# Rotary tables made resident and loaded early; first query group summed on the vector engine; first attention block reordered on scalar and vector engines

A Trainium2 kernel in raw Bass, reviewed for correctness before it was run.

## The reference

~~~python
import numpy as np
import jax
import jax.numpy as jnp
def _softmax(x, axis=-1):
    return jax.nn.softmax(x, axis=axis)
def _gelu(x):
    return jax.nn.gelu(x, approximate=True)
def _silu(x):
    return jax.nn.silu(x)
def _sigmoid(x):
    return jax.nn.sigmoid(x)
def _layernorm(x, axis=-1, eps=1e-05):
    m = jnp.mean(x, axis=axis, keepdims=True)
    v = jnp.var(x, axis=axis, keepdims=True)
    return (x - m) / jnp.sqrt(v + eps)
def _scatter_add(tgt, idx, src, axis=0):
    return tgt.at[idx].add(src)
def _segment_sum(src, seg, n):
    return jax.ops.segment_sum(src, seg, n)
kernel_name = 'mk_prb_d1_jaxref_r8_3fcf5b'
def setup_inputs(seed: int=0):
    np.random.seed(seed)
    _w = jnp.asarray
    def _L0_attn_setup():
        import math
        import jax, jax.numpy as jnp
        import numpy as np
        NUM_HEADS = 32
        NUM_KV_HEADS = 8
        HEAD_DIM = 128
        HIDDEN = 512
        ROPE_THETA = 500000.0
        ROPE_FACTOR = 8.0
        HIGH_FF = 4.0
        LOW_FF = 1.0
        ORIG_MAX_POS = 1024
        def _llama3_inv_freq():
            inv = 1.0 / ROPE_THETA ** (np.arange(0, HEAD_DIM, 2, dtype=np.float32) / HEAD_DIM)
            wavelen = 2.0 * np.pi / inv
            low_wl = ORIG_MAX_POS / LOW_FF
            high_wl = ORIG_MAX_POS / HIGH_FF
            inv_scaled = np.where(wavelen > low_wl, inv / ROPE_FACTOR, inv)
            smooth = (ORIG_MAX_POS / wavelen - LOW_FF) / (HIGH_FF - LOW_FF)
            smoothed = (1.0 - smooth) / ROPE_FACTOR * inv + smooth * inv
            is_medium = (wavelen <= low_wl) & (wavelen >= high_wl)
            return jnp.asarray(np.where(is_medium, smoothed, inv_scaled), dtype=jnp.float32)
        def _rotate_half(x):
            h = x.shape[-1] // 2
            return jnp.concatenate([-x[..., h:], x[..., :h]], axis=-1)
        key = jax.random.key(seed)
        ks = jax.random.split(key, 5)
        s = 0.02
        return {'x': jax.random.normal(ks[0], (1, 256, HIDDEN), dtype=jnp.float32), 'Wq': jax.random.normal(ks[1], (NUM_HEADS * HEAD_DIM, HIDDEN), dtype=jnp.float32) * s, 'Wk': jax.random.normal(ks[2], (NUM_KV_HEADS * HEAD_DIM, HIDDEN), dtype=jnp.float32) * s, 'Wv': jax.random.normal(ks[3], (NUM_KV_HEADS * HEAD_DIM, HIDDEN), dtype=jnp.float32) * s, 'Wo': jax.random.normal(ks[4], (HIDDEN, NUM_HEADS * HEAD_DIM), dtype=jnp.float32) * s}
    _L0_attn_in = _L0_attn_setup()
    def _L0_ffn_setup():
        import jax, jax.numpy as jnp
        import numpy as np
        DIM = 512
        INTER = 128
        E = 16
        GROUPS = 4
        LIM = 2
        K = 2
        SHARED_INTER = 2 * INTER
        SCALE = 1.0
        key = jax.random.key(seed)
        ks = jax.random.split(key, 16)
        def n(k, shape, s=0.02):
            return jax.random.normal(k, shape, jnp.float32) * s
        return {'x': jax.random.normal(ks[0], (1, 256, DIM), jnp.float32), 'router_w': n(ks[1], (DIM, E)), 'router_b': n(ks[2], (E,)), 'router_bias': n(ks[3], (E,), 1.0), 'ew1': n(ks[4], (E, DIM, INTER)), 'eb1': n(ks[5], (E, INTER)), 'ew2': n(ks[6], (E, DIM, INTER)), 'eb2': n(ks[7], (E, INTER)), 'ew3': n(ks[8], (E, INTER, DIM)), 'eb3': n(ks[9], (E, DIM)), 'sw1': n(ks[10], (DIM, SHARED_INTER)), 'sb1': n(ks[11], (SHARED_INTER,)), 'sw2': n(ks[12], (DIM, SHARED_INTER)), 'sb2': n(ks[13], (SHARED_INTER,)), 'sw3': n(ks[14], (SHARED_INTER, DIM)), 'sb3': n(ks[15], (DIM,))}
    _L0_ffn_in = _L0_ffn_setup()
    _d = {'L0_attn_x': _L0_attn_in['x'], 'L0_attn_Wq': _L0_attn_in['Wq'], 'L0_attn_Wk': _L0_attn_in['Wk'], 'L0_attn_Wv': _L0_attn_in['Wv'], 'L0_attn_Wo': _L0_attn_in['Wo'], 'L0_ffn_router_w': _L0_ffn_in['router_w'], 'L0_ffn_router_b': _L0_ffn_in['router_b'], 'L0_ffn_router_bias': _L0_ffn_in['router_bias'], 'L0_ffn_ew1': _L0_ffn_in['ew1'], 'L0_ffn_eb1': _L0_ffn_in['eb1'], 'L0_ffn_ew2': _L0_ffn_in['ew2'], 'L0_ffn_eb2': _L0_ffn_in['eb2'], 'L0_ffn_ew3': _L0_ffn_in['ew3'], 'L0_ffn_eb3': _L0_ffn_in['eb3'], 'L0_ffn_sw1': _L0_ffn_in['sw1'], 'L0_ffn_sb1': _L0_ffn_in['sb1'], 'L0_ffn_sw2': _L0_ffn_in['sw2'], 'L0_ffn_sb2': _L0_ffn_in['sb2'], 'L0_ffn_sw3': _L0_ffn_in['sw3'], 'L0_ffn_sb3': _L0_ffn_in['sb3']}
    _x0 = _d['L0_attn_x']
    _d['L0_attn_x'] = jax.random.normal(jax.random.fold_in(jax.random.key(seed), 1), (2, 512, 512), dtype=_x0.dtype)
    del _x0
    return _d
def reference(L0_attn_x, L0_attn_Wq, L0_attn_Wk, L0_attn_Wv, L0_attn_Wo, L0_ffn_router_w, L0_ffn_router_b, L0_ffn_router_bias, L0_ffn_ew1, L0_ffn_eb1, L0_ffn_ew2, L0_ffn_eb2, L0_ffn_ew3, L0_ffn_eb3, L0_ffn_sw1, L0_ffn_sb1, L0_ffn_sw2, L0_ffn_sb2, L0_ffn_sw3, L0_ffn_sb3):
    def _L0_attn_ref(x, Wq, Wk, Wv, Wo):
        import math
        import jax, jax.numpy as jnp
        import numpy as np
        NUM_HEADS = 32
        NUM_KV_HEADS = 8
        HEAD_DIM = 128
        HIDDEN = 512
        ROPE_THETA = 500000.0
        ROPE_FACTOR = 8.0
        HIGH_FF = 4.0
        LOW_FF = 1.0
        ORIG_MAX_POS = 1024
        def _llama3_inv_freq():
            inv = 1.0 / ROPE_THETA ** (np.arange(0, HEAD_DIM, 2, dtype=np.float32) / HEAD_DIM)
            wavelen = 2.0 * np.pi / inv
            low_wl = ORIG_MAX_POS / LOW_FF
            high_wl = ORIG_MAX_POS / HIGH_FF
            inv_scaled = np.where(wavelen > low_wl, inv / ROPE_FACTOR, inv)
            smooth = (ORIG_MAX_POS / wavelen - LOW_FF) / (HIGH_FF - LOW_FF)
            smoothed = (1.0 - smooth) / ROPE_FACTOR * inv + smooth * inv
            is_medium = (wavelen <= low_wl) & (wavelen >= high_wl)
            return jnp.asarray(np.where(is_medium, smoothed, inv_scaled), dtype=jnp.float32)
        def _rotate_half(x):
            h = x.shape[-1] // 2
            return jnp.concatenate([-x[..., h:], x[..., :h]], axis=-1)
        B, T, _ = x.shape
        G = NUM_HEADS // NUM_KV_HEADS
        q = jnp.einsum('bth,oh->bto', x, Wq).reshape(B, T, NUM_HEADS, HEAD_DIM).transpose(0, 2, 1, 3)
        k = jnp.einsum('bth,oh->bto', x, Wk).reshape(B, T, NUM_KV_HEADS, HEAD_DIM).transpose(0, 2, 1, 3)
        v = jnp.einsum('bth,oh->bto', x, Wv).reshape(B, T, NUM_KV_HEADS, HEAD_DIM).transpose(0, 2, 1, 3)
        inv_freq = _llama3_inv_freq()
        pos = jnp.arange(T, dtype=jnp.float32)
        freqs = pos[:, None] * inv_freq[None, :]
        emb = jnp.concatenate([freqs, freqs], axis=-1)
        cos, sin = (jnp.cos(emb), jnp.sin(emb))
        q = q * cos + _rotate_half(q) * sin
        k = k * cos + _rotate_half(k) * sin
        qg = q.reshape(B, NUM_KV_HEADS, G, T, HEAD_DIM)
        scale = 1.0 / math.sqrt(HEAD_DIM)
        scores = jnp.einsum('bkgtd,bksd->bkgts', qg, k) * scale
        causal = jnp.tril(jnp.ones((T, T), dtype=bool))
        scores = jnp.where(causal, scores, -jnp.inf)
        attn = jax.nn.softmax(scores, axis=-1)
        out = jnp.einsum('bkgts,bksd->bkgtd', attn, v)
        out = out.reshape(B, NUM_HEADS, T, HEAD_DIM).transpose(0, 2, 1, 3).reshape(B, T, NUM_HEADS * HEAD_DIM)
        return jnp.einsum('bto,ho->bth', out, Wo)
    def _L0_ffn_ref(x, router_w, router_b, router_bias, ew1, eb1, ew2, eb2, ew3, eb3, sw1, sb1, sw2, sb2, sw3, sb3):
        import jax, jax.numpy as jnp
        import numpy as np
        DIM = 512
        INTER = 128
        E = 16
        GROUPS = 4
        LIM = 2
        K = 2
        SHARED_INTER = 2 * INTER
        SCALE = 1.0
        shape = x.shape
        xt = x.reshape(-1, DIM)
        T = xt.shape[0]
        logits = xt @ router_w + router_b
        scores = jax.nn.softmax(logits.astype(jnp.float32), axis=-1) + router_bias
        g = scores.reshape(T, GROUPS, E // GROUPS)
        _, gidx = jax.lax.top_k(g.max(axis=-1), LIM)
        keep = jnp.zeros((T, GROUPS), bool).at[jnp.arange(T)[:, None], gidx].set(True)
        masked = jnp.where(keep[:, :, None], g, -jnp.inf).reshape(T, E)
        _, idx = jax.lax.top_k(masked, K)
        vals = (jnp.take_along_axis(scores, idx, axis=1) * SCALE).astype(x.dtype)
        gate = jnp.zeros((T, E), x.dtype).at[jnp.arange(T)[:, None], idx].add(vals)
        def step(y, p):
            w1, b1, w2, b2, w3, b3, ge = p
            h = jax.nn.silu(xt @ w1 + b1) * (xt @ w2 + b2)
            return (y + ge[:, None] * (h @ w3 + b3), None)
        y, _ = jax.lax.scan(step, jnp.zeros_like(xt), (ew1, eb1, ew2, eb2, ew3, eb3, gate.T))
        z = jax.nn.silu(xt @ sw1 + sb1) * (xt @ sw2 + sb2) @ sw3 + sb3
        return (y + z).reshape(shape)
    x = L0_attn_x
    xn = _layernorm(x, axis=-1)
    x = x + _L0_attn_ref(xn, L0_attn_Wq, L0_attn_Wk, L0_attn_Wv, L0_attn_Wo) + _L0_ffn_ref(xn, L0_ffn_router_w, L0_ffn_router_b, L0_ffn_router_bias, L0_ffn_ew1, L0_ffn_eb1, L0_ffn_ew2, L0_ffn_eb2, L0_ffn_ew3, L0_ffn_eb3, L0_ffn_sw1, L0_ffn_sb1, L0_ffn_sw2, L0_ffn_sb2, L0_ffn_sw3, L0_ffn_sb3)
    return x
_drawn_inputs = setup_inputs
def setup_inputs(seed=0):
    import zlib
    import numpy as np
    out = dict(_drawn_inputs(seed))
    spreads = {}
    factors = {'L0_attn_Wq': 4.271,
     'L0_attn_Wk': 4.181,
     'L0_ffn_router_w': 8.0,
     'L0_ffn_router_b': 184.084,
     'L0_ffn_eb1': 8.0,
     'L0_ffn_eb2': 8.0,
     'L0_ffn_sb1': 36.075,
     'L0_ffn_sb2': 34.934,
     'L0_ffn_sb3': 2.862}
    for name, (base, spread) in spreads.items():
        noise = np.random.default_rng([zlib.crc32(name.encode()), seed]).standard_normal(out[name].shape)
        drawn = base * np.exp(spread * noise) if base else spread * noise
        out[name] = jnp.asarray(drawn.astype(out[name].dtype))
    for name, factor in factors.items():
        out[name] = (out[name] * factor).astype(out[name].dtype)
    return out
~~~

## The kernel before

This version passed the check below.

Parts that the change does not touch are left out, as marked.

~~~python
from contextlib import ExitStack
import numpy as np
import concourse.bass as bass
from concourse import mybir
F32 = mybir.dt.float32
F32R = mybir.dt.float32r
BF16 = mybir.dt.bfloat16
ALU = mybir.AluOpType
ACT = mybir.ActivationFunctionType
AX_X = mybir.AxisListType.X
P = 128
B, T, D = 2, 512, 512
TB = T // P
NB = B * TB
HC = D // P
HEADS, KV = 32, 8
G = HEADS // KV
E, GROUPS, TOPG, TOPK = 16, 4, 2, 2
EG = E // GROUPS
SLOTS = E + 2
PAIRS = SLOTS // 2
EPS = 1e-5
BIG = 3.0e38
MASKED = -1.0e38
TR_BANKS, ROUTE_BANK, GATE_BANKS = (5, 6), 7, (4, 5)
LT_BANKS = (3, 4)
UP_BANKS, LIN_BANKS, DOWN_BANKS = (0, 1), (2, 3), (4, 5, 6, 7)
B3_BANKS = UP_BANKS + LIN_BANKS
S_BANKS, PROJ_BANK, OUT_BANK, PT_BANKS, OT_BANK = (0, 1, 2), 3, 4, (5, 6), 7
FIRST_Q_BANKS, FIRST_KV_BANKS, FIRST_KT_BANK = (0, 1, 4, 5), (2, 3), 6
SHARE = [((0, 1), (2, 3)), ((0, 1), (2, 3)), ((0,), (1,), (2,), (3,)), ((0,), (1,), (2,), (3,))]
HALVES = [((0,), (1,)), ((0,), (1,)), ((0, 1), (2, 3)), ((0, 1), (2, 3))]
USES = 12
USE0 = [0, 2, 4, 8]
TRS = 10
TR0 = [0, 1, 3, 6]
Q_SLOT, Q_ORDER = (4, 0, 1, 3), (1, 2, 5, 6)
K_SLOT, K_ORDER, V_SLOT, V_ORDER = 2, 3, 4, 4
def wait_count(eng, sem, value):
    if not isinstance(value, int) or value > 0:
        eng.wait_ge(sem, value)
def count(per_step, g, b, k):
    return (2 * per_step) * g + (per_step * b + k)
def block_before(g, b, i, n=1):
    i -= n
    return (g, b, i) if i >= 0 else (g, 0, i + TB) if b else (g - 1, 1, i + TB)
def build(nc, x, wq, wk, wv, wo, experts, eb3, router_w, router_b, router_bias,
          q_cos, q_sin, k_rot, out):
    gate_rows = nc.dram_tensor("gate_rows", (E, B * T), F32).ap()
    xt = x.rearrange("(n p) d -> n p d", p=P)
    ot = out.rearrange("(n p) d -> n p d", p=P)
    with ExitStack() as ctx:
        def sb(name, shape, dt=F32, stack=ctx):
            return stack.enter_context(nc.sbuf_tensor(name, shape, dt))
        def sem(name):
            return ctx.enter_context(nc.semaphore(name))
        y = sb("y", [P, NB, D])
        xT_hi = sb("xT_hi", [P, HC, B * T], F32R)
        xT_lo = sb("xT_lo", [P, HC, B * T], F32R)
        ident = sb("ident", [P, P])
        ident16 = sb("ident16", [P, P], BF16)
        causal = sb("causal", [P, P], BF16)
        bank = [ctx.enter_context(nc.psum_tensor(f"bank{i}", [P, 512], F32)) for i in range(8)]
        raw = sb("raw", [P, 5, D])
        wq_hi = sb("wq_hi", [P, G, D], F32R)
        wq_lo = sb("wq_lo", [P, G, D], F32R)
        wkv_hi = sb("wkv_hi", [P, HC, 2, P], F32R)
        wkv_lo = sb("wkv_lo", [P, HC, 2, P], F32R)
        early = ExitStack()
        with ExitStack() as stage1:
            xn = sb("xn", [P, NB, D], stack=stage1)
        h_hi = sb("h_hi", [P, 2, B, T], F32R, early)
        h_lo = sb("h_lo", [P, 2, B, T], F32R, early)
        stats = sb("stats", [P, NB, 6], stack=early)
        mv = sb("mv", [P, NB, 2], stack=early)
        lnt = sb("lnt", [P, 4, NB], stack=early)
        rw = sb("rw", [P, HC, E], stack=early)
        rw_hi = sb("rw_hi", [P, HC, E], F32R, early)
        rw_lo = sb("rw_lo", [P, HC, E], F32R, early)
        rb = sb("rb", [P, 2, E], stack=early)
# ... lines 81 to 84 left out
        grp = sb("grp", [P, 3, NB, GROUPS], stack=early)
        beat = sb("beat", [P, 2, NB, E, E], stack=early)
        before = sb("before", [P, E, E], stack=early)
        gates = sb("gates", [P, NB, P], stack=early)
        gT = sb("gT", [P, B * T], stack=early)
        gT_hi = sb("gT_hi", [P, B * T], F32R, early)
        gT_lo = sb("gT_lo", [P, B * T], F32R, early)
        b3 = sb("b3", [P, D], stack=early)
        b3_hi = sb("b3_hi", [P, D], F32R, early)
        b3_lo = sb("b3_lo", [P, D], F32R, early)
        eraw = sb("eraw", [P, 2, 3 * D + 2], stack=early)
        ew_hi = sb("ew_hi", [P, 2, 3, D], F32R, early)
        ew_lo = sb("ew_lo", [P, 2, 3, D], F32R, early)
        ebias = sb("ebias", [P, 2, 2], stack=early)
        gate = sb("gate", [P, 2, B * T], stack=early)
        act_out = sb("act_out", [P, 2, T], stack=early)
        hid = sb("hid", [P, 2, T], stack=early)
        early.close()
        qc = sb("qc", [P, T])
        qs = sb("qs", [P, T])
        kr = sb("kr", [P, TB, 3, 64])
        wo_hi = sb("wo_hi", [P, G, D], F32R)
        wo_lo = sb("wo_lo", [P, G, D], F32R)
        q_hi = sb("q_hi", [P, B, G, T], F32R)
        q_lo = sb("q_lo", [P, B, G, T], F32R)
        kT_hi = sb("kT_hi", [P, B, T], F32R)
        kT_lo = sb("kT_lo", [P, B, T], F32R)
        v_hi = sb("v_hi", [P, B, TB, P], F32R)
        v_lo = sb("v_lo", [P, B, TB, P], F32R)
        rot = sb("rot", [P, 3, T])
        krot = sb("krot", [P, 2, 2, P])
        ksum = sb("ksum", [P, TB, P])
        prob = sb("prob", [P, 2, G, T])
        pT_hi = sb("pT_hi", [P, 2, G * P], F32R)
        pT_lo = sb("pT_lo", [P, 2, G * P], F32R)
        oT_hi = sb("oT_hi", [P, 2, G, P], F32R)
        oT_lo = sb("oT_lo", [P, 2, G, P], F32R)
        nmax = sb("nmax", [P, TB * G])
        psum_row = sb("psum_row", [P, TB * G])
# ... lines 124 to 139 left out
        up_psum, silu_ok, lin_ok, h_ok = sem("up_psum"), sem("silu_ok"), sem("lin_ok"), sem("h_ok")
        h_hi_ok, h_split, down_psum, down_added = sem("h_hi_ok"), sem("h_split"), sem("down_psum"), sem("down_added")
        tables_in = sem("tables_in")
        raw_in = [sem(f"raw_in{s}") for s in range(5)]
        w_hi_ok, w_split, wo_hi_ok, wo_split = sem("w_hi_ok"), sem("w_split"), sem("wo_hi_ok"), sem("wo_split")
        q_psum, q_turned, q_summed, q_hi_ok, q_split = (sem(n) for n in ("q_psum", "q_turned", "q_summed", "q_hi_ok", "q_split"))
        kv_psum, k_turned, k_summed, v_hi_ok, v_split = (sem(n) for n in ("kv_psum", "k_turned", "k_summed", "v_hi_ok", "v_split"))
        kT_psum, kT_hi_ok, kT_split = sem("kT_psum"), sem("kT_hi_ok"), sem("kT_split")
# ... lines 148 to 153 left out
        EXPERTS_DONE = NB * PAIRS
        @block.sync
        def _(sp):
            def load(slot, src):
                sp.dma_start(raw[:, slot, :], src).then_inc(raw_in[slot], 16)
            for n in range(NB):
                sp.dma_start(y[:, n, :], xt[n]).then_inc(x_in[n], 16)
            sp.dma_start(rw[:, :, :], router_w.rearrange("(c p) e -> p c e", p=P)).then_inc(small_in, 16)
            sp.dma_start(rb[:, 0, :], router_b.partition_broadcast(P)).then_inc(small_in, 16)
            sp.dma_start(rb[:, 1, :], router_bias.partition_broadcast(P)).then_inc(small_in, 16)
            sp.wait_ge(b3_zero, 1)
            sp.dma_start(b3[0:E + 1, :], eb3).then_inc(small_in, 16)
            for s in range(2):
                sp.dma_start(eraw[:, s, :], experts[s]).then_inc(eraw_in[s], 16)
            sp.wait_ge(gT_copied, 1)
            sp.dma_start(gate_rows, gT[0:E, :]).then_inc(gate_stored, 16)
            sp.wait_ge(gate_stored, 16)
            for h in range(G):
                load(Q_SLOT[h], wq[h])
            load(K_SLOT, wk[0])
            with sp.Fori(1, PAIRS) as q:
                for s in range(2):
                    sp.wait_ge(ew_split, 6 * q + (s - 1))
                    sp.dma_start(eraw[:, s, :], experts[bass.ds(2 * q + s, 1), :, :].rearrange("a p n -> (a p) n"))\
                      .then_inc(eraw_in[s], 16)
                for s in range(2):
                    sp.wait_ge(lin_ok, 4 * q + (s - 1))
                    sp.dma_start(gate[:, s, :], gate_rows[bass.ds(2 * q + (s - 2), 1), :].partition_broadcast(P)
                                 .rearrange("p a t -> p (a t)")).then_inc(gate_in[s], 16)
            sp.wait_ge(w_split, 1)
            load(V_SLOT, wv[0])
            sp.wait_ge(down_psum, EXPERTS_DONE)
            sp.dma_start(qc[:, :], q_cos).then_inc(tables_in, 16)
            sp.dma_start(qs[:, :], q_sin).then_inc(tables_in, 16)
            sp.dma_start(kr[:, :, :, :], k_rot).then_inc(tables_in, 16)
            def key_head(g, more):
                def row(t, n):
                    return t[bass.ds(n, 1), :, :].rearrange("a p n -> (a p) n")
                for c, order in enumerate((Q_ORDER[1], Q_ORDER[2], K_ORDER, Q_ORDER[3])):
                    sp.wait_ge(w_split, 6 * g + order)
                    load(c, row(wo, G * g + c))
                if more:
                    sp.wait_ge(w_split, 6 * g + V_ORDER)
                    load(Q_SLOT[0], row(wq, G * g + G))
                    sp.wait_ge(wo_split, 4 * g + 1)
                    load(Q_SLOT[1], row(wq, G * g + (G + 1)))
                    sp.wait_ge(wo_split, 4 * g + 3)
                    load(Q_SLOT[2], row(wq, G * g + (G + 2)))
                    load(K_SLOT, row(wk, g + 1))
                    sp.wait_ge(wo_split, 4 * g + 4)
                    load(Q_SLOT[3], row(wq, G * g + (G + 3)))
                    sp.wait_ge(w_split, 6 * g + (6 + Q_ORDER[0]))
                    load(V_SLOT, row(wv, g + 1))
# ... lines 207 to 214 left out
        def _(pool):
# ... lines 216 to 232 left out
            def expert_weights(q):
# ... lines 234 to 243 left out
                for s in range(2):
                    wait_count(pool, down_psum, 8 * q)
                    pool.sem_inc(pool_free, 1)
                    split(ew_hi[:, s, 2, :], ew_lo[:, s, 2, :], eraw[:, s, 2 * D:3 * D],
                          ew_hi_ok, ew_split, 6 * q + (5 + s))
            expert_weights(0)
            with pool.Fori(1, PAIRS) as q:
                expert_weights(q)
            def add_q(g, b, h):
                pool.wait_ge(q_turned, count(4, g, b, h + 1))
                wait_count(pool, q_split, count(4, g, b, h))
                nc.gpsimd.tensor_tensor(rot[:, 2, :], rot[:, 0, :], rot[:, 1, :], ALU.add).then_inc(q_summed, 1)
            def add_k(g, b, i):
                pool.wait_ge(k_turned, count(2, g, b, i + 1))
                nc.gpsimd.tensor_tensor(ksum[:, 2 * i:2 * i + 2, :], krot[:, 0], krot[:, 1], ALU.add)\
                    .then_inc(k_summed, 1)
            def split_q(g, h, used):
# ... lines 261 to 267 left out
                pool.wait_ge(raw_in[slot], 32 * g + (16, 32)[kv])
                pool.sem_inc(pool_free, 1)
                src = raw[:, slot, :].rearrange("p (c o) -> p c o", c=HC)
                split(wkv_hi[:, :, kv, :], wkv_lo[:, :, kv, :], src, w_hi_ok, w_split, 6 * g + order)
            def normalise(g, b, i):
                pool.wait_ge(rsum_ok, count(4, g, b, i + 1))
                pool.sem_inc(pool_free, 1)
                for h in range(G):
                    row = prob[:, i % 2, h, 0:P * (i + 1)]
                    last = nc.gpsimd.tensor_scalar(row, row, rsum[:, G * i + h:G * i + h + 1], 1.0, ALU.mult, ALU.mult)
                last.then_inc(prob_ok, 1)
            split_q(0, 0, 0)
            split_q(0, 1, 0)
            split_kv(0, 0, 0)
            split_kv(0, 1, 0)
            split_q(0, 2, 0)
            split_q(0, 3, 0)
            add_k(0, 0, 0)
            add_q(0, 0, 0)
            add_k(0, 0, 1)
            add_q(0, 0, 1)
            add_q(0, 0, 2)
            add_q(0, 0, 3)
            def step(g, b, more):
                ng, nb = (g, 1) if b == 0 else (g + 1, 0)
                feeds = more or b == 0
                for i in range(TB):
                    if feeds and i:
                        add_q(ng, nb, i - 1)
                    normalise(g, b, i)
                    if feeds and i < 2:
                        add_k(ng, nb, i)
                    if feeds and i == TB - 1:
                        add_q(ng, nb, i)
                    if more:
                        if (b, i) == (0, 1):
                            split_q(g + 1, 0, count(4, g, 1, 1))
                        if (b, i) == (0, 2):
                            split_q(g + 1, 1, count(4, g, 1, 2))
                            split_kv(g + 1, 0, count(2, g, 1, 2))
                        if (b, i) == (0, 3):
# ... lines 309 to 318 left out
        def _(act):
# ... lines 320 to 348 left out
            with act.Fori(1, PAIRS) as q:
                pair(q)
            def hi_q(g, b, h):
                act.wait_ge(q_summed, count(4, g, b, h + 1))
                nc.scalar.activation(q_hi[:, b, h, :], rot[:, 2, :], ACT.Copy).then_inc(q_hi_ok, 1)
            def hi_v(g, b, i, at=PROJ_BANK):
                act.wait_ge(k_turned, count(2, g, b, i + 1))
                if i == 0:
                    wait_count(act, pv_done, count(TRS, g, b, TR0[TB - 1] + 2 - 2 * TRS))
                src = bank[at].rearrange("p (n k o) -> p n k o", n=2, k=2)[:, :, 1, :]
                nc.scalar.activation(v_hi[:, b, 2 * i:2 * i + 2, :], src, ACT.Copy).then_inc(v_hi_ok, 1)
            def hi_kT(g, b, at=PROJ_BANK):
                act.wait_ge(kT_psum, count(1, g, b, 1))
                nc.scalar.activation(kT_hi[:, b, :], bank[at][:, :], ACT.Copy).then_inc(kT_hi_ok, 1)
            def exps(g, b, i, m):
                use = USE0[i] + m
                act.wait_ge(max_ok, count(USES, g, b, use + 1))
# ... lines 366 to 371 left out
            def hi_oT(pg, pb, pi):
                act.wait_ge(pv_done, count(TRS, pg, pb, TR0[pi] + pi + 1))
                wait_count(act, o_psum, count(4 * G, pg, pb, G * (pi - 1)))
                nc.scalar.activation(oT_hi[:, pi % 2], bank[OT_BANK].rearrange("p (h t) -> p h t", h=G), ACT.Copy)\
                    .then_inc(oT_hi_ok, 1)
            def hi_pT(g, b, n):
                act.wait_ge(pT_psum, count(TRS, g, b, n + 1))
                wait_count(act, pv_done, count(TRS, g, b, n - 1))
                nc.scalar.activation(pT_hi[:, n % 2, :], bank[PT_BANKS[n % 2]][:, :], ACT.Copy).then_inc(pT_hi_ok, 1)
            hi_v(0, 0, 0, FIRST_KV_BANKS[0])
            hi_v(0, 0, 1, FIRST_KV_BANKS[1])
            hi_q(0, 0, 0)
            hi_q(0, 0, 1)
            hi_kT(0, 0, FIRST_KT_BANK)
            hi_q(0, 0, 2)
            hi_q(0, 0, 3)
            def hi_wo(g, c):
                if not isinstance(g, int) or g > 0:
                    act.wait_ge(o_psum, 32 * g + (c - 3))
                act.wait_ge(raw_in[c], 32 * g + 32)
                nc.scalar.activation(wo_hi[:, c, :], raw[:, c, :], ACT.Copy).then_inc(wo_hi_ok, 1)
            def slot(g, b, i, more, begun):
                following = (g, 1) if b == 0 else (g + 1, 0)
                feeds = more or b == 0
                last = block_before(g, b, i)
                values = [last[:2] + (TR0[last[2]] + j,) for j in range(last[2] + 1)] if begun else []
                if i == 0:
                    if begun:
                        hi_q(g, b, TB - 1)
                        hi_pT(*values[0])
                    exps(g, b, 0, 0)
                    if begun:
                        hi_pT(*values[1])
                    exps(g, b, 0, 1)
                    for v in values[2:]:
                        hi_pT(*v)
                    if feeds:
                        hi_v(*following, 0)
                if i == 1:
                    hi_pT(*values[0])
                    exps(g, b, 1, 0)
                    if b == 0:
                        hi_wo(g, 0)
                    exps(g, b, 1, 1)
                    if b == 0:
                        hi_wo(g, 1)
                if i >= 2:
                    exps(g, b, i, 0)
                    hi_pT(*values[0])
                    exps(g, b, i, 1)
                    hi_pT(*values[1])
                    for v in values[2:]:
                        hi_pT(*v)
                    exps(g, b, i, 2)
                    if feeds and i == 2:
                        hi_kT(*following)
                    exps(g, b, i, 3)
                if feeds and i:
                    hi_q(*following, i - 1)
                if feeds and i == 1:
                    hi_v(*following, 1)
                if begun:
                    hi_oT(*last)
                if b == 0 and i == 1:
                    hi_wo(g, 2)
                    hi_wo(g, 3)
            def key_head(g, more, first=False):
                for n in range(B * TB):
                    slot(g, n // TB, n % TB, more, n > 0 or not first)
            key_head(0, True, first=True)
            with act.Fori(1, KV - 1) as g:
                key_head(g, True)
            key_head(KV - 1, False)
            for j in range(TB):
                hi_pT(KV - 1, 1, TR0[TB - 1] + j)
            hi_oT(KV - 1, 1, TB - 1)
        @block.vector
        def _(dve):
# ... lines 450 to 464 left out
            var, std, inv, tmp = (lnt[:, k, :] for k in range(4))
            nc.vector.tensor_scalar(var, mv[:, :, 1], EPS, None, ALU.add).then_inc(var_ready, 1)
            dve.wait_ge(std_ready, 1)
            link(nc.vector.reciprocal(inv, std))
            link(nc.vector.tensor_tensor(tmp, inv, inv, ALU.mult))
            link(nc.vector.tensor_tensor(tmp, tmp, var, ALU.mult))
            link(nc.vector.tensor_scalar(tmp, tmp, -0.5, 1.5, ALU.mult, ALU.add))
            link(nc.vector.tensor_tensor(inv, inv, tmp, ALU.mult))
            for n in range(NB):
# ... lines 474 to 487 left out
            def hidden(q, t):
# ... lines 489 to 496 left out
                nc.vector.scalar_tensor_tensor(h, bank[LIN_BANKS[t % 2]][:, :], ebias[:, s, 1:2],
                                               gate[:, s, b * T:(b + 1) * T], ALU.add, ALU.mult).then_inc(lin_ok, 1)
                dve.wait_ge(lin_ok, 4 * q + (t + 1))
                dve.wait_ge(silu_ok, 4 * q + (t + 1))
# ... lines 501 to 517 left out
            link(nc.vector.tensor_tensor(score, score, over_blocks(rb[:, 1, :]), ALU.add))
            def top(result, v, n, k, between=lambda t: None):
                v_i = v.unsqueeze(3).broadcast_to([P, NB, n, n])
                v_j = v.unsqueeze(2).broadcast_to([P, NB, n, n])
# ... lines 522 to 544 left out
            def add_down(q, b):
                for k in range(TB):
                    n = TB * b + k
                    dve.wait_ge(down_psum, 8 * q + (n + 1))
                    nc.vector.tensor_tensor(y[:, n, :], y[:, n, :], bank[DOWN_BANKS[n % 4]][:, :], ALU.add)\
                        .then_inc(down_added, 1)
# ... lines 551 to 567 left out
            add_down(PAIRS - 1, 1)
            dve.wait_ge(tables_in, 48)
            def turn_q1(g, b, h, at=PROJ_BANK):
                dve.wait_ge(q_psum, count(4, g, b, h + 1))
                wait_count(dve, q_summed, count(4, g, b, h))
                nc.vector.tensor_tensor(rot[:, 0, :], bank[at][:, :], qc[:, :], ALU.mult)
            def turn_q2(g, b, h, at=PROJ_BANK):
                q = bank[at]
                nc.vector.tensor_tensor(rot[0:64, 1, :], q[64:128, :], qs[64:128, :], ALU.mult)
                nc.vector.tensor_tensor(rot[64:128, 1, :], q[0:64, :], qs[0:64, :], ALU.mult).then_inc(q_turned, 1)
            def lo_q(g, b, h):
                dve.wait_ge(q_hi_ok, count(4, g, b, h + 1))
                nc.vector.tensor_tensor(q_lo[:, b, h, :], rot[:, 2, :], q_hi[:, b, h, :].bitcast(F32), ALU.subtract)\
                    .then_inc(q_split, 1)
            def turn_k(g, b, i, at=PROJ_BANK):
                k = bank[at].rearrange("p (n k f o) -> p n k f o", n=2, k=2, f=2)[:, :, 0]
                table = kr[:, 2 * i:2 * i + 2]
                one, two = (krot[:, m].rearrange("p n (f o) -> p n f o", f=2) for m in range(2))
                dve.wait_ge(kv_psum, count(2, g, b, i + 1))
# ... lines 587 to 589 left out
                nc.vector.tensor_tensor(two[:, :, 1, :], k[:, :, 0, :], table[:, :, 2, :], ALU.mult)\
                    .then_inc(k_turned, 1)
            def lo_v(g, b, i, at=PROJ_BANK):
                src = bank[at].rearrange("p (n k o) -> p n k o", n=2, k=2)[:, :, 1, :]
                dve.wait_ge(v_hi_ok, count(2, g, b, i + 1))
                nc.vector.tensor_tensor(v_lo[:, b, 2 * i:2 * i + 2, :], src, v_hi[:, b, 2 * i:2 * i + 2, :].bitcast(F32),
                                        ALU.subtract).then_inc(v_split, 1)
            def lo_kT(g, b, at=PROJ_BANK):
                dve.wait_ge(kT_hi_ok, count(1, g, b, 1))
                nc.vector.tensor_tensor(kT_lo[:, b, :], bank[at][:, :], kT_hi[:, b, :].bitcast(F32),
                                        ALU.subtract).then_inc(kT_split, 1)
            def maxima(g, b, i, m):
                heads = SHARE[i][m]
                use, k = USE0[i] + m, len(heads)
# ... lines 604 to 606 left out
                nc.vector.tensor_reduce(nmax[:, col:col + k], s, AX_X, ALU.max, negate=True).then_inc(max_ok, 1)
            def inverse_sums(g, b, i):
                dve.wait_ge(exps_ok, count(USES, g, b, USE0[i] + len(SHARE[i])))
                nc.vector.reciprocal(rsum[:, G * i:G * i + G], psum_row[:, G * i:G * i + G]).then_inc(rsum_ok, 1)
            def lo_oT(pg, pb, pi):
                dve.wait_ge(oT_hi_ok, count(4, pg, pb, pi + 1))
                nc.vector.tensor_tensor(oT_lo[:, pi % 2], bank[OT_BANK].rearrange("p (h t) -> p h t", h=G),
                                        oT_hi[:, pi % 2].bitcast(F32), ALU.subtract).then_inc(oT_split, 1)
            def add_out(pg, pb, pi):
                dve.wait_ge(o_psum, count(4 * G, pg, pb, G * (pi + 1)))
                n = TB * pb + pi
                nc.vector.tensor_tensor(y[:, n, :], y[:, n, :], bank[OUT_BANK][:, :], ALU.add).then_inc(o_added, 1)
            def lo_pT(g, b, n):
                dve.wait_ge(pT_hi_ok, count(TRS, g, b, n + 1))
                nc.vector.tensor_tensor(pT_lo[:, n % 2, :], bank[PT_BANKS[n % 2]][:, :],
                                        pT_hi[:, n % 2, :].bitcast(F32), ALU.subtract).then_inc(pT_split, 1)
            turn_k(0, 0, 0, FIRST_KV_BANKS[0])
            lo_v(0, 0, 0, FIRST_KV_BANKS[0])
            turn_k(0, 0, 1, FIRST_KV_BANKS[1])
            lo_v(0, 0, 1, FIRST_KV_BANKS[1])
            for h in range(G):
                turn_q1(0, 0, h, FIRST_Q_BANKS[h])
                turn_q2(0, 0, h, FIRST_Q_BANKS[h])
                if h == 2:
                    lo_kT(0, 0, FIRST_KT_BANK)
                lo_q(0, 0, h)
            def lo_wo(g, c):
                dve.wait_ge(wo_hi_ok, 4 * g + (c + 1))
                nc.vector.tensor_tensor(wo_lo[:, c, :], raw[:, c, :], wo_hi[:, c, :].bitcast(F32),
                                        ALU.subtract).then_inc(wo_split, 1)
            def slot(g, b, i, more, begun, begun2):
                following = (g, 1) if b == 0 else (g + 1, 0)
                feeds = more or b == 0
                last = block_before(g, b, i)
                values = [last[:2] + (TR0[last[2]] + j,) for j in range(last[2] + 1)] if begun else []
                if feeds and i == 1:
                    turn_q1(*following, 0)
                maxima(g, b, i, 0)
                if i == 0:
                    if begun:
                        lo_q(g, b, TB - 1)
                    for v in values[:2]:
                        lo_pT(*v)
                    maxima(g, b, 0, 1)
                    for v in values[2:3]:
                        lo_pT(*v)
                    inverse_sums(g, b, 0)
                    for v in values[3:]:
                        lo_pT(*v)
                    if feeds:
                        turn_k(*following, 0)
                        lo_v(*following, 0)
                if i == 1:
                    if feeds:
                        turn_q2(*following, 0)
                    lo_pT(*values[0])
                    maxima(g, b, 1, 1)
                    if b == 0:
                        lo_wo(g, 0)
                    inverse_sums(g, b, 1)
                    if feeds:
                        turn_k(*following, 1)
                        lo_q(*following, 0)
                        lo_v(*following, 1)
                    if b == 0:
                        lo_wo(g, 1)
                if i >= 2:
                    if feeds:
                        turn_q1(*following, i - 1)
                    maxima(g, b, i, 1)
                    lo_pT(*values[0])
                    if feeds:
                        turn_q2(*following, i - 1)
                    lo_pT(*values[1])
                    maxima(g, b, i, 2)
                    for v in values[2:]:
                        lo_pT(*v)
                    maxima(g, b, i, 3)
                    if feeds and i == 2:
                        lo_kT(*following)
                    inverse_sums(g, b, i)
                    if feeds:
                        lo_q(*following, i - 1)
                if feeds and i == 3:
                    turn_q1(*following, 3)
                    turn_q2(*following, 3)
                if begun:
                    lo_oT(*last)
                if b == 0 and i == 1:
                    lo_wo(g, 2)
                    lo_wo(g, 3)
                if begun2:
                    add_out(*block_before(g, b, i, 2))
            def key_head(g, more, first=False):
                for n in range(B * TB):
                    slot(g, n // TB, n % TB, more, n > 0 or not first, n > 1 or not first)
            key_head(0, True, first=True)
            with dve.Fori(1, KV - 1) as g:
# ... lines 705 to 712 left out
        def _(pe):
# ... lines 714 to 769 left out
            def down(q, b):
# ... lines 771 to 773 left out
                for k in range(TB):
# ... lines 775 to 777 left out
                    product(bank[DOWN_BANKS[n % 4]][:, :],
                            [(h_hi[:, s, b, cols], h_lo[:, s, b, cols], ew_hi[:, s, 2, :], ew_lo[:, s, 2, :])
                             for s in range(2)]).then_inc(down_psum, 1)
            up(0, 0)
            logits_by_token()
# ... lines 783 to 798 left out
            down(PAIRS - 1, 1)
            def project_q(g, b, h, c, weights, at=None):
                span = slice(b * T, (b + 1) * T)
                if c == 0 and weights:
                    pe.wait_ge(w_split, 6 * g + Q_ORDER[h])
                if c == 0 and at is None:
# ... lines 805 to 808 left out
                    else:
                        pe.wait_ge(q_turned, count(4, g, b, 3))
                q, col = bank[PROJ_BANK if at is None else at][:, :], slice(c * P, (c + 1) * P)
                nc.tensor.matmul(q, wq_lo[:, h, col], xT_hi[:, c, span], start=c == 0, stop=False)
                nc.tensor.matmul(q, wq_hi[:, h, col], xT_lo[:, c, span], start=False, stop=False)
                last = nc.tensor.matmul(q, wq_hi[:, h, col], xT_hi[:, c, span], start=False, stop=c == HC - 1)
                if c == HC - 1:
                    last.then_inc(q_psum, 1)
            def project_kv(g, b, i, k, weights, at=None):
                if weights and k == 0:
                    pe.wait_ge(w_split, 6 * g + V_ORDER)
                if at is None and k == 0:
                    pe.wait_ge(q_turned, count(4, g, b, i))
                n = TB * b + 2 * i + k
                cols = slice(n * P, (n + 1) * P)
# ... lines 824 to 827 left out
                if k == 1:
                    last.then_inc(kv_psum, 1)
            def transpose_k(g, b, at=None):
                if at is None:
                    pe.wait_ge(q_turned, count(4, g, b, 2))
                pe.wait_ge(k_summed, count(2, g, b, 2))
                for k in range(TB):
# ... lines 835 to 854 left out
            def transpose_p(g, b, i, j):
# ... lines 856 to 862 left out
                last.then_inc(pT_psum, 1)
            def values(g, b, i, j):
                n = TR0[i] + j
                pe.wait_ge(pT_split, count(TRS, g, b, n + 1))
# ... lines 867 to 871 left out
                nc.tensor.matmul(bank[OT_BANK][:, :], a_hi, c_hi, start=False, stop=j == i).then_inc(pv_done, 1)
            def project_out(pg, pb, pi, h, wo_of=None):
                if wo_of is not None:
                    pe.wait_ge(wo_split, 4 * wo_of + (h + 1))
                if h == 0:
# ... lines 877 to 884 left out
            pe.wait_ge(lin_ok, 4 * PAIRS)
            project_kv(0, 0, 0, 0, True, FIRST_KV_BANKS[0])
            project_kv(0, 0, 0, 1, True, FIRST_KV_BANKS[0])
            for h in range(G):
                if h == 0:
                    project_kv(0, 0, 1, 0, True, FIRST_KV_BANKS[1])
                    project_kv(0, 0, 1, 1, True, FIRST_KV_BANKS[1])
                if h == 2:
                    pe.wait_ge(down_added, EXPERTS_DONE)
                    transpose_k(0, 0, FIRST_KT_BANK)
                for c in range(HC):
                    project_q(0, 0, h, c, True, FIRST_Q_BANKS[h])
            def slot(g, b, i, more, begun, begun2):
                ng, nb = (g, 1) if b == 0 else (g + 1, 0)
                last, last2 = block_before(g, b, i), block_before(g, b, i, 2)
                steps_q, steps_kv, steps_out = [], [], []
                if more or b == 0:
                    steps_q = [lambda c=c: project_q(ng, nb, i, c, b == 1) for c in range(HC)]
                    if i < 2:
                        steps_kv = [lambda k=k: project_kv(ng, nb, i, k, b == 1) for k in range(2)]
                    elif i == 2:
                        steps_kv = [lambda: transpose_k(ng, nb)]
                if begun2:
                    wo_of = g if b == 0 and i == 2 else None
                    steps_out = [lambda h=h: project_out(*last2, h, wo_of) for h in range(G)]
                out, kv, q = steps_out, steps_kv, steps_q
                if i == 0 and not begun:
                    ahead, between, rest = kv, [], q
                elif i == 0:
                    ahead, between = out[:2], [[], kv[:1], kv[1:], out[2:3]]
                    rest = out[3:] + q
                elif i == 1:
                    ahead, between, rest = [], [out[:2] + kv], out[2:] + q
                elif i == 2:
                    ahead, between, rest = [], [out[:2], kv], out[2:] + q
                else:
                    ahead, between, rest = [], [out[:1], q[:1], q[1:]], out[1:]
                n = last[2] + 1 if begun else 0
                scores(g, b, i, 0)
                for j in range(min(2, n)):
# ... lines 925 to 928 left out
                for j in range(len(between)):
                    for work in between[j]:
                        work()
                    if j < n:
                        values(*last, j)
                    if j + 2 < n:
                        transpose_p(*last, j + 2)
                for work in rest:
                    work()
            def key_head(g, more, first=False):
                for n in range(B * TB):
                    slot(g, n // TB, n % TB, more, n > 0 or not first, n > 1 or not first)
            key_head(0, True, first=True)
            with pe.Fori(1, KV - 1) as g:
# ... lines 943 to 947 left out
            for j in range(TB):
                project_out(KV - 1, 1, TB - 2, j)
                values(*last, j)
                if j + 2 < TB:
                    transpose_p(*last, j + 2)
            for h in range(G):
                project_out(*last, h)
def rotary_tables():
# ... lines 956 to 962 left out
    freq = np.where(medium, smoothed, scaled).astype(np.float32)
    angle = np.arange(T, dtype=np.float32)[:, None] * freq[None, :]
    cos, sin = np.cos(angle), np.sin(angle)
    scale = np.float32(1.0 / np.sqrt(P))
    q_cos = np.concatenate([cos.T, cos.T]) * scale
    q_sin = np.concatenate([sin.T, -sin.T]) * scale
    k_rot = np.stack([cos, -sin, sin], axis=1).reshape(TB, P, 3, half).transpose(1, 0, 2, 3)
    return [np.ascontiguousarray(a, dtype=np.float32) for a in (q_cos, q_sin, k_rot)]
def kernel(L0_attn_x, L0_attn_Wq, L0_attn_Wk, L0_attn_Wv, L0_attn_Wo, L0_ffn_router_w, L0_ffn_router_b,
           L0_ffn_router_bias, L0_ffn_ew1, L0_ffn_eb1, L0_ffn_ew2, L0_ffn_eb2, L0_ffn_ew3, L0_ffn_eb3,
# ... lines 973 to 1005 left out
    args = [nc.dram_tensor(k, a.shape, mybir.dt.from_np(a.dtype), kind="ExternalInput").ap()
            for k, a in arrays.items()]
    result = nc.dram_tensor("result", (B * T, D), F32, kind="ExternalOutput").ap()
# ... lines 1009 to 1012 left out
~~~

## The change

The change shortens the passage from the expert layers into attention. The rotary tables get their own SBUF, so their DMAs run during the experts instead of after the last down projection. The four rotary sums of the first query group move from the Pool engine to the vector engine, with each low-part subtraction delayed by one head so that the scalar engine's copy overlaps it. In the very first attention block the next batch's first key/value projection starts without waiting for all four queries, and its rotation and split are interleaved with the two score blocks.

~~~diff
--- before.py
+++ after.py
@@ -58,8 +58,11 @@
         xT_hi = sb("xT_hi", [P, HC, B * T], F32R)
         xT_lo = sb("xT_lo", [P, HC, B * T], F32R)
         ident = sb("ident", [P, P])
         ident16 = sb("ident16", [P, P], BF16)
+        qc = sb("qc", [P, T])
+        qs = sb("qs", [P, T])
+        kr = sb("kr", [P, TB, 3, 64])
         causal = sb("causal", [P, P], BF16)
         bank = [ctx.enter_context(nc.psum_tensor(f"bank{i}", [P, 512], F32)) for i in range(8)]
         raw = sb("raw", [P, 5, D])
         wq_hi = sb("wq_hi", [P, G, D], F32R)
@@ -99,11 +102,8 @@
         gate = sb("gate", [P, 2, B * T], stack=early)
         act_out = sb("act_out", [P, 2, T], stack=early)
         hid = sb("hid", [P, 2, T], stack=early)
         early.close()
-        qc = sb("qc", [P, T])
-        qs = sb("qs", [P, T])
-        kr = sb("kr", [P, TB, 3, 64])
         wo_hi = sb("wo_hi", [P, G, D], F32R)
         wo_lo = sb("wo_lo", [P, G, D], F32R)
         q_hi = sb("q_hi", [P, B, G, T], F32R)
         q_lo = sb("q_lo", [P, B, G, T], F32R)
@@ -170,8 +170,11 @@
             sp.wait_ge(gate_stored, 16)
             for h in range(G):
                 load(Q_SLOT[h], wq[h])
             load(K_SLOT, wk[0])
+            sp.dma_start(qc[:, :], q_cos).then_inc(tables_in, 16)
+            sp.dma_start(qs[:, :], q_sin).then_inc(tables_in, 16)
+            sp.dma_start(kr[:, :, :, :], k_rot).then_inc(tables_in, 16)
             with sp.Fori(1, PAIRS) as q:
                 for s in range(2):
                     sp.wait_ge(ew_split, 6 * q + (s - 1))
                     sp.dma_start(eraw[:, s, :], experts[bass.ds(2 * q + s, 1), :, :].rearrange("a p n -> (a p) n"))\
@@ -181,12 +184,8 @@
                     sp.dma_start(gate[:, s, :], gate_rows[bass.ds(2 * q + (s - 2), 1), :].partition_broadcast(P)
                                  .rearrange("p a t -> p (a t)")).then_inc(gate_in[s], 16)
             sp.wait_ge(w_split, 1)
             load(V_SLOT, wv[0])
-            sp.wait_ge(down_psum, EXPERTS_DONE)
-            sp.dma_start(qc[:, :], q_cos).then_inc(tables_in, 16)
-            sp.dma_start(qs[:, :], q_sin).then_inc(tables_in, 16)
-            sp.dma_start(kr[:, :, :, :], k_rot).then_inc(tables_in, 16)
             def key_head(g, more):
                 def row(t, n):
                     return t[bass.ds(n, 1), :, :].rearrange("a p n -> (a p) n")
                 for c, order in enumerate((Q_ORDER[1], Q_ORDER[2], K_ORDER, Q_ORDER[3])):
@@ -282,13 +281,9 @@
             split_kv(0, 1, 0)
             split_q(0, 2, 0)
             split_q(0, 3, 0)
             add_k(0, 0, 0)
-            add_q(0, 0, 0)
             add_k(0, 0, 1)
-            add_q(0, 0, 1)
-            add_q(0, 0, 2)
-            add_q(0, 0, 3)
             def step(g, b, more):
                 ng, nb = (g, 1) if b == 0 else (g + 1, 0)
                 feeds = more or b == 0
                 for i in range(TB):
@@ -394,15 +389,17 @@
                 following = (g, 1) if b == 0 else (g + 1, 0)
                 feeds = more or b == 0
                 last = block_before(g, b, i)
                 values = [last[:2] + (TR0[last[2]] + j,) for j in range(last[2] + 1)] if begun else []
-                if i == 0:
-                    if begun:
-                        hi_q(g, b, TB - 1)
-                        hi_pT(*values[0])
+                if i == 0 and not begun:
                     exps(g, b, 0, 0)
-                    if begun:
-                        hi_pT(*values[1])
+                    hi_v(*following, 0)
+                    exps(g, b, 0, 1)
+                elif i == 0:
+                    hi_q(g, b, TB - 1)
+                    hi_pT(*values[0])
+                    exps(g, b, 0, 0)
+                    hi_pT(*values[1])
                     exps(g, b, 0, 1)
                     for v in values[2:]:
                         hi_pT(*v)
                     if feeds:
@@ -626,11 +623,15 @@
             lo_v(0, 0, 1, FIRST_KV_BANKS[1])
             for h in range(G):
                 turn_q1(0, 0, h, FIRST_Q_BANKS[h])
                 turn_q2(0, 0, h, FIRST_Q_BANKS[h])
+                if h > 0:
+                    lo_q(0, 0, h - 1)
                 if h == 2:
                     lo_kT(0, 0, FIRST_KT_BANK)
-                lo_q(0, 0, h)
+                dve.wait_ge(q_turned, h + 1)
+                nc.vector.tensor_tensor(rot[:, 2, :], rot[:, 0, :], rot[:, 1, :], ALU.add).then_inc(q_summed, 1)
+            lo_q(0, 0, TB - 1)
             def lo_wo(g, c):
                 dve.wait_ge(wo_hi_ok, 4 * g + (c + 1))
                 nc.vector.tensor_tensor(wo_lo[:, c, :], raw[:, c, :], wo_hi[:, c, :].bitcast(F32),
                                         ALU.subtract).then_inc(wo_split, 1)
@@ -641,11 +642,15 @@
                 values = [last[:2] + (TR0[last[2]] + j,) for j in range(last[2] + 1)] if begun else []
                 if feeds and i == 1:
                     turn_q1(*following, 0)
                 maxima(g, b, i, 0)
-                if i == 0:
-                    if begun:
-                        lo_q(g, b, TB - 1)
+                if i == 0 and not begun:
+                    turn_k(*following, 0)
+                    maxima(g, b, 0, 1)
+                    lo_v(*following, 0)
+                    inverse_sums(g, b, 0)
+                elif i == 0:
+                    lo_q(g, b, TB - 1)
                     for v in values[:2]:
                         lo_pT(*v)
                     maxima(g, b, 0, 1)
                     for v in values[2:3]:
@@ -900,9 +905,10 @@
                 steps_q, steps_kv, steps_out = [], [], []
                 if more or b == 0:
                     steps_q = [lambda c=c: project_q(ng, nb, i, c, b == 1) for c in range(HC)]
                     if i < 2:
-                        steps_kv = [lambda k=k: project_kv(ng, nb, i, k, b == 1) for k in range(2)]
+                        steps_kv = [lambda k=k: project_kv(ng, nb, i, k, b == 1, None if begun else PROJ_BANK)
+                                    for k in range(2)]
                     elif i == 2:
                         steps_kv = [lambda: transpose_k(ng, nb)]
                 if begun2:
                     wo_of = g if b == 0 and i == 2 else None
~~~

## The check

The check is the build for the chip, then a run in the instruction-level simulator with its race detector on. The run must end, and the outputs must be finite and agree with the reference within bounds. The ways it can end:

A. it passes
B. a data race: two accesses to the same memory (SBUF, PSUM or DRAM) that nothing orders, a PSUM bank conflict among them
C. a semaphore race: a wait that different increments can meet, or an increment or clear that is not ordered with a wait and can change what the wait sees
D. deadlock or hang: instructions wait on each other for ever, whether the build finds the cycle, the simulator stops, or the run times out
E. NaN or inf turns up in an output or on the way
F. wrong values: finite, but they differ from the reference by more than the check allows
G. a read of memory that was never written or still holds another tile's data, or an access out of bounds
H. the build refuses the kernel: no space, an operand or instruction that the hardware rules do not allow, or a check of the builder such as low-precision accumulation
I. the chip stops the program with an error

## The review, before the run

**Tables and space.** `qc`, `qs` and `kr` take 2048 + 2048 + 3072 = 7168 bytes per partition, and now sit ahead of the overlaid region.
- The permanent part grows from 84992 to 92160 bytes. The visible early tensors add 111264, giving 203424 plus the omitted router tensors.
- The Trainium skill's SBUF page leaves about 208 KiB (212992) on trn2, so about 9.5 KB remain. Router tensors of `[P, NB, E]` take 512 bytes each.
- The late overlay keeps its old end near 200.8 KB.
- `tables_in` still gets three increments of 16 against `dve.wait_ge(tables_in, 48)`.

**Lost ordering from the removed SP wait.** The tables no longer wait on `down_psum`, and the early tensors move 7168 bytes up. `rot` now lies roughly over `eraw`.
- The vector engine still runs `add_down(PAIRS - 1, 1)` before the table wait. Its last wait is 8·8 + 8 = 72 = `EXPERTS_DONE`.
- Those matmuls needed the last weight and hidden splits, so the early readers are finished.
- Scalar and Pool late writes start from `k_turned` or later. The `wo` loads go to `raw`, which is not overlaid.

**`rot` and `q_summed`, first head group.**
- The sum of head h reads `rot` rows 0 and 1 after `dve.wait_ge(q_turned, h + 1)`. A wait is needed here: the skill's VectorE page says the DRAIN does not make a same-engine read-after-write safe.
- `turn_q1` for head h+1 overwrites row 0 only after `q_summed` reaches h+1.
- Row 2 is read by the scalar copy, and `lo_q(0, 0, h - 1)` waits `q_hi_ok` ≥ h before the next sum is issued. That wait also covers `lo_q`'s own read of the vector engine's earlier sum.
- `lo_q(h-1)` reads row 2 and the next sum writes it, on one engine with no completion wait between. The `q_turned` wait covers only work issued before `lo_q`. This is write-after-read in one FIFO with the same element order, so the later write cannot overtake the read. It deserves the least trust, because it depends on the detector accepting in-order write-after-read.

**Two engines incrementing `q_summed`.** The vector engine makes increments 1 to 4. Pool's first is `add_q(0, 1, 0)`, which waits `q_turned` ≥ 5 and `q_split` ≥ 4. The fourth `q_split` follows `q_hi_ok` 4, which follows `q_summed` 4. The increments are totally ordered, and later counts are unchanged because four Pool sums were replaced by four vector sums.

**Bank 3 in the first block.** `None if begun else PROJ_BANK` skips the wait `q_turned` ≥ 4. Bank 3 is also `FIRST_KV_BANKS[1]`, last read by `turn_k`, `hi_v` and `lo_v` of (0, 0, 1).
- The PE issues `scores(g, b, i, 0)` first. It consumes `q_lo` and `kT_lo`, which the vector engine produces after that `lo_v`; `lo_v` itself waits for the scalar copy.
- The matmul therefore cannot reach bank 3 early. Only n = 0 is affected; block 1 again waits `q_turned` ≥ 5.

**Deadlock in the prologue.** Each sum feeds `hi_q`, and `lo_q` is one head behind. `lo_kT` at h = 2 needs `hi_kT`, which comes after `hi_q(0, 0, 1)`; that needs sum 1, already issued. Transposing the keys needs `k_summed` 2, and Pool now runs both `add_k` calls without a query sum between them.

**Deadlock in block 0.** The vector order is max 0, `turn_k`, max 1, `lo_v`, inverse. The scalar order is exp 0, `hi_v`, exp 1.
- `turn_k` needs `kv_psum` 3 from `ahead`. `hi_v` needs `k_turned` 3. Its `pv_done` count is 10 + 6 + 2 − 20 = −2, so that wait is skipped.
- Score block 1 needs only first-group queries. The query projection in `rest` comes after both score blocks. No cycle appears with the key/value step on either side of score block 1.
- While `hi_v` reads bank 3, the second maximum reads a score bank, so there is no collision.

**Numerics and shapes.** The sum is the same fp32 addition over all 128 partitions, with in-range indices and written inputs.

A 0.82, B 0.08, C 0.03, D 0.02, E 0.01, F 0.01, G 0.01, H 0.015, I 0.005

Forecast: A

## The result

The version failed with a data race.

~~~text
RaceCondition: Single-core race (core 0)
WRITE(rot) without proper synchronization with prior op READ(rot) which is DVE instruction #275, but this WRITE is only synchronized with DVE instructions through #274.
Prior Instruction I-1748 : DVE TensorTensor wait:S[q_hi_ok]>=1 out=[dt.float32r@q_lo_set:[[4096, 128], [1, 512]]] in=[dt.float32@rot_set+1024:[[1536, 128], [1, 512]], dt.float32@q_hi_set:[[4096, 128], [1, 512]]] op=AluOpType.subtract  update:S[q_split]++1
Current Instruction I-1750 : DVE TensorTensor wait:S[q_turned]>=2 out=[dt.float32@rot_set+1024:[[1536, 128], [1, 512]]] in=[dt.float32@rot_set:[[1536, 128], [1, 512]], dt.float32@rot_set+512:[[1536, 128], [1, 512]]] op=AluOpType.add  update:S[q_summed]++1
~~~

## The repair

A later version passed the same check. Against the failing version:

~~~diff
--- before.py
+++ after.py
@@ -623,18 +623,19 @@
             lo_v(0, 0, 1, FIRST_KV_BANKS[1])
             for h in range(G):
                 turn_q1(0, 0, h, FIRST_Q_BANKS[h])
                 turn_q2(0, 0, h, FIRST_Q_BANKS[h])
                 if h > 0:
                     lo_q(0, 0, h - 1)
                 if h == 2:
                     lo_kT(0, 0, FIRST_KT_BANK)
                 dve.wait_ge(q_turned, h + 1)
+                wait_count(dve, q_split, h)
                 nc.vector.tensor_tensor(rot[:, 2, :], rot[:, 0, :], rot[:, 1, :], ALU.add).then_inc(q_summed, 1)
             lo_q(0, 0, TB - 1)
             def lo_wo(g, c):
                 dve.wait_ge(wo_hi_ok, 4 * g + (c + 1))
                 nc.vector.tensor_tensor(wo_lo[:, c, :], raw[:, c, :], wo_hi[:, c, :].bitcast(F32),
                                         ALU.subtract).then_inc(wo_split, 1)
             def slot(g, b, i, more, begun, begun2):
                 following = (g, 1) if b == 0 else (g + 1, 0)
                 feeds = more or b == 0
~~~

## Why

The fault is a write-after-read on row 2 of `rot`, inside the new vector-engine loop for the first query group. Row 2 starts 2 × 512 = 1024 elements into the tile, which is the `rot_set+1024` in both instructions of the message.

In code order, the trip h = 1 issues the following on the vector engine:
1. `turn_q1(0, 0, 1, ...)` writes row 0.
2. `turn_q2(0, 0, 1, ...)` writes row 1 in two halves. The second half carries the increment that brings `q_turned` to 2.
3. `lo_q(0, 0, 0)` waits `q_hi_ok` ≥ 1, reads `rot[:, 2, :]`, writes `q_lo` and increments `q_split`. This is I-1748, vector instruction #275.
4. The sum waits `q_turned` ≥ 2 and writes `rot[:, 2, :]`. This is I-1750.

The only wait of the sum is `dve.wait_ge(q_turned, h + 1)`. Its second increment comes from the last half of `turn_q2`, which stands directly before `lo_q`. So it proves completion through #274 and says nothing of #275, just as the message states. `lo_q` signals its own completion on `q_split`, and the sum does not wait on that. The race detector does not accept issue order on one engine as completion of the earlier read.

The earlier version had the guard. `add_q` on Pool held two waits: `pool.wait_ge(q_turned, count(4, g, b, h + 1))` for the inputs, and `wait_count(pool, q_split, count(4, g, b, h))` for the reader of row 2. With g = b = 0 these come to h + 1 and h. The change carried the first across to the vector engine and dropped the second. It also moved `lo_q(0, 0, h - 1)` to a point after the `turn_q2` whose increment the sum waits on, so no other wait covers that read.

Trips 2 and 3 have the same form. At h = 2, `lo_kT` stands between `lo_q(0, 0, 1)` and the sum, but its wait on `kT_hi_ok` does not show that `lo_q` has finished. The printed report names only the pair at h = 1, so faults at the later trips are read from the code, not run.

The repair adds one line, `wait_count(dve, q_split, h)`, before the sum. For h = 0 the helper emits no wait, and there is no earlier reader. For h = 1, 2 and 3 it waits for exactly the increments of `lo_q(0, 0, 0)` to `lo_q(0, 0, h - 1)`. Those stand earlier in the same engine's order, so the wait cannot block on something behind it. This is a real ordering: the write starts only after the read is complete, so the line does more than silence the check.

After the loop, `lo_q(0, 0, TB - 1)` raises `q_split` to 4. Pool's next writer of row 2, `add_q(0, 1, 0)`, still waits for that count.

The rest of the change is untouched by the repair, and the repaired version passed. The resident tables, their early loads, the reordered first block and the skipped `q_turned` wait for bank 3 therefore have nothing to do with the failure.

## On a chip

Harm on a chip is not shown and looks unlikely: the sum streams row 2 in the same element order as the earlier read, on an engine with an in-order queue. The Trainium skill's "VectorE: DVE Perf Modes" page measures stale data for a same-engine read after write without a semaphore, but it reports no write-after-read case between two instructions. The view that only the checker objects rests on that reasoning from the code, not on a measurement.

## The review in hindsight

The review found the right pair of instructions, stated that the `q_turned` wait "covers only work issued before `lo_q`", and called the place the one that "deserves the least trust". It still forecast A and gave B only 0.08.

The step that went wrong is "This is write-after-read in one FIFO with the same element order, so the later write cannot overtake the read." That argues about the datapath, while the check asks for a completion wait that orders the two accesses. The review itself noted that the outcome "depends on the detector accepting in-order write-after-read", and then assumed that it does, with no line to support it.

The printed diff and the old `add_q` show what was dropped. The old sum carried two waits, and the second, `wait_count(pool, q_split, count(4, g, b, h))`, guarded exactly this read. The replacement kept only the first. The review checked what `q_turned` and `q_summed` now order, but did not list the waits of the removed instruction and ask where each had gone.

Its other findings, on the tables, `tables_in`, bank 3 and deadlock, agree with the repaired version passing.

## What to carry to other kernels

When an instruction moves from one engine to another, list every wait that the old one held and find what stands for each in the new place, including waits that only protect a buffer's last reader. A semaphore wait orders at most the work up to the instruction that made the increment; anything issued after it, even on the same engine, is not covered by that wait. For this race detector, program order on the vector engine did not discharge a write-after-read, so put a wait that covers the reader's completion, or an explicit drain, before writing the buffer again.
